# A change to a kernel

A Trainium2 kernel in Tile for eight cores. Each change is traced through the code before it is run; then its result is given, and at the end why.

## The inputs

From the reference program:

~~~python
kernel_name = 'mk_macaron_d2_jaxref_r8_78617c'
~~~

The reference program's inputs, by name, type and shape, before any split over the cores:

~~~text
L0_attn_x: bfloat16 [8, 512, 128]
L0_attn_Wq: bfloat16 [128, 128]
L0_attn_bq: bfloat16 [128]
L0_attn_Wk: bfloat16 [128, 128]
L0_attn_bk: bfloat16 [128]
L0_attn_Wv: bfloat16 [128, 128]
L0_attn_bv: bfloat16 [128]
L0_attn_Wo: bfloat16 [128, 128]
L0_attn_bo: bfloat16 [128]
L0_ffn_W1: bfloat16 [8, 128, 512]
L0_ffn_b1: bfloat16 [8, 512]
L0_ffn_W2: bfloat16 [8, 512, 128]
L0_ffn_b2: bfloat16 [8, 128]
L0_ffn_Wr: bfloat16 [128, 8]
L0_ffn_br: bfloat16 [8]
L1_attn_Wq: bfloat16 [128, 128]
L1_attn_Wk: bfloat16 [128, 128]
L1_attn_Wv: bfloat16 [128, 128]
L1_attn_Wo: bfloat16 [128, 128]
L1_ffn_router_w: bfloat16 [16, 128]
L1_ffn_router_b: bfloat16 [16]
L1_ffn_w1: bfloat16 [16, 128, 512]
L1_ffn_b1: bfloat16 [16, 512]
L1_ffn_w2: bfloat16 [16, 512, 128]
L1_ffn_b2: bfloat16 [16, 128]
~~~

## The kernel

This version passes the check below.

~~~python
import numpy as np
import concourse.bass as bass
from concourse import mybir
BF = mybir.dt.bfloat16
F32 = mybir.dt.float32
F16 = mybir.dt.float16
ACT = mybir.ActivationFunctionType
ALU = mybir.AluOpType
PSUM = bass.MemoryType.PSUM
AX = mybir.AxisListType
def input_shard_spec():
    return {"L0_attn_x": (("core_a", "core_b", "hbm"), None, None)}
def _consts():
    import ml_dtypes
    bf = ml_dtypes.bfloat16
    p = np.arange(128)
    c = {}
    c["identf"] = np.eye(128, dtype=np.float32)
    c["identb"] = np.eye(128).astype(bf)
    rot = np.zeros((128, 128), np.float32)
    for o in range(128):
        if o % 8 < 4:
            rot[o + 4, o] = -1.0
        else:
            rot[o - 4, o] = 1.0
    c["rot"] = rot.astype(bf)
    c["upper"] = (p[:, None] < p[None, :]).astype(bf)
    c["center"] = (np.eye(128) - 1.0 / 128).astype(bf)
    c["ones"] = np.ones((128, 128), bf)
    drop = np.eye(128, dtype=np.float32)
    drop[0, :] = -1.0
    drop[0, 0] = 0.0
    c["drop"] = drop.astype(bf)
    c["hmask"] = (p[:, None] // 8 == p[None, :] // 8).astype(np.float32)
    c["hmask16"] = (p[:, None] // 8 == np.arange(16)[None, :]).astype(np.float32)
    inv = 1.0 / 10000.0 ** (np.arange(0, 8, 2, dtype=np.float32) / np.float32(8))
    pos = (np.arange(2)[:, None, None] * 256 + np.arange(128)[None, None, :] * 2 + np.arange(2)[None, :, None]).reshape(-1).astype(np.float32)
    fr = pos[None, :] * inv[p % 4][:, None].astype(np.float32)
    c["cos"] = np.cos(fr).astype(np.float32)
    c["sin"] = np.sin(fr).astype(np.float32)
    c["before"] = np.broadcast_to(
        (np.arange(8)[None, :] < np.arange(8)[:, None]).astype(np.float32)[None], (128, 8, 8)
    ).copy()
    return c
def kernel(tc, ins, outs):
    nc = tc.nc
    out = outs[0]
    with (
        tc.tile_pool(name="const", bufs=1) as cp,
        tc.tile_pool(name="work", bufs=2) as wp,
        tc.tile_pool(name="h", bufs=5) as hp,
        tc.tile_pool(name="raw", bufs=1) as rp,
        tc.tile_pool(name="psA", bufs=2, space=PSUM) as psA,
        tc.tile_pool(name="psY", bufs=2, space=PSUM) as psY,
        tc.tile_pool(name="psB", bufs=2, space=PSUM) as psB,
    ):
        pid = nc.partition_id(engines=[mybir.EngineType.DVE])
        x = [cp.tile([128, 2, 128], F32, name=f"x{h}") for h in range(2)]
        xb = [cp.tile([128, 2, 128], BF, name=f"xb{h}") for h in range(2)]
        xin = ins["L0_attn_x"][0].rearrange("(h p i) d -> h p i d", h=2, i=2)
        nc.sync.dma_start(out=xb[0][:], in_=xin[0])
        nc.scalar.dma_start(out=xb[1][:], in_=xin[1])
        nc.scalar.preload_act_table(ACT.Gelu_apprx_tanh)
        K = {}
        for name, arr in _consts().items():
            h = nc.inline_tensor(arr, name="c_" + name)
            t = cp.tile(list(arr.shape), BF if arr.dtype != np.float32 else F32, name="k_" + name)
            K[name] = (t, h)
        def cload(eng, *names):
            for n in names:
                t, h = K[n]
                eng.dma_start(out=t[:], in_=h[:])
        def load(eng, shape, src, name, dt=BF):
            t = cp.tile(shape, dt, name=name)
            eng.dma_start(out=t[:], in_=src)
            return t
        def bcast_load(eng, ap1d, n, name):
            return load(eng, [128, n], ap1d.unsqueeze(0).broadcast_to([128, n]), name)
        cload(nc.scalar, "drop", "identf")
        b1s = {}
        b1s[0] = load(nc.scalar, [1, 8, 512], ins["L0_ffn_b1"].rearrange("(o e) f -> o e f", o=1), "b1s0")
        Wr0b = load(nc.gpsimd, [128, 8], ins["L0_ffn_Wr"][:, :], "Wr0b")
        Wr0r = bcast_load(nc.gpsimd, ins["L0_ffn_Wr"][0, :], 8, "Wr0r")
        br0 = load(nc.gpsimd, [1, 8], ins["L0_ffn_br"].rearrange("(o e) -> o e", o=1), "br0")
        b20 = load(nc.scalar, [8, 128], ins["L0_ffn_b2"][:, :], "b20")
        W1r, W1, W2 = {}, {}, {}
        for l, E in ((0, 8), (1, 16)):
            W1r[l] = [cp.tile([128, 2, 512], BF, name=f"W1r_{l}_{e}", tag=f"W1r_{e}") for e in range(E // 2)]
            W1[l] = [cp.tile([128, 4, 128], F16, name=f"W1_{l}_{e}") for e in range(E)]
            W2[l] = [cp.tile([128, 2, 4, 128], BF, name=f"W2_{l}_{e}") for e in range(E // 2)]
        def load_ffn(l, E, w1, w2):
            for e in range(E // 2):
                nc.sync.dma_start(out=W1r[l][e][:], in_=w1[2 * e : 2 * e + 2].rearrange("e d f -> d e f"))
                nc.sync.dma_start(
                    out=W2[l][e][:], in_=w2[2 * e : 2 * e + 2].rearrange("e (p c) d -> p e c d", c=4)
                )
        load_ffn(0, 8, ins["L0_ffn_W1"], ins["L0_ffn_W2"])
        cload(nc.sync, "identb", "rot", "ones")
        aw = {}
        def load_attn(l):
            for n in "kqvo":
                aw[l + n] = load(nc.sync, [128, 128], ins[f"{l}_attn_W{n}"][:, :], f"{l}W{n}n")
        load_attn("L0")
        bqk = cp.tile([128, 2], BF, name="bqk")
        nc.sync.dma_start(out=bqk[:, 0:1], in_=ins["L0_attn_bq"][:].rearrange("(p o) -> p o", o=1))
        nc.sync.dma_start(out=bqk[:, 1:2], in_=ins["L0_attn_bk"][:].rearrange("(p o) -> p o", o=1))
        cload(nc.sync, "cos", "sin", "hmask16")
        bv = bcast_load(nc.sync, ins["L0_attn_bv"][:], 128, "bv")
        bo = bcast_load(nc.sync, ins["L0_attn_bo"][:], 128, "bo")
        Wr1n = load(nc.sync, [16, 128], ins["L1_ffn_router_w"][:, :], "Wr1n")
        br1 = load(nc.sync, [1, 16], ins["L1_ffn_router_b"].rearrange("(o e) -> o e", o=1), "br1")
        b1s[1] = load(nc.sync, [1, 16, 512], ins["L1_ffn_b1"].rearrange("(o e) f -> o e f", o=1), "b1s1")
        b21 = load(nc.sync, [16, 128], ins["L1_ffn_b2"][:, :], "b21")
        load_ffn(1, 16, ins["L1_ffn_w1"], ins["L1_ffn_w2"])
        load_attn("L1")
        cload(nc.sync, "center", "hmask", "upper", "before")
        identf, identb = K["identf"][0], K["identb"][0]
        hm, hm16, ones, rot = K["hmask"][0], K["hmask16"][0], K["ones"][0], K["rot"][0]
        upper, before = K["upper"][0], K["before"][0]
        neghalf = cp.tile([128, 2], F32, name="neghalf")
        nc.gpsimd.memset(neghalf[:], -0.5)
        dummy = cp.tile([128, 128], BF, name="dummy")
        nc.vector.memset(dummy[:], 0.0)
        Wr0 = cp.tile([128, 8], F32, name="Wr0")
        Wr1 = cp.tile([128, 16], F32, name="Wr1")
        bcol = cp.tile([128, 4], F32, name="bcol")
        bf_sel = cp.tile([128, 8], F32, name="bf_sel")
        vaug = [cp.tile([128, 2, 16, 9], BF, name=f"vaug{h}") for h in range(2)]
        qr = [cp.tile([128, 256], F16, name=f"qr{h}") for h in range(2)]
        kr = [cp.tile([128, 256], F16, name=f"kr{h}") for h in range(2)]
        kms = [cp.tile([128, 16, 256], F16, name=f"kms{h}") for h in range(2)]
        def mm(o, l, r, start, stop):
            nc.tensor.matmul(o, lhsT=l, rhs=r, start=start, stop=stop, skip_group_check=True)
        def warm(n):
            wt = psA.tile([128, 4, 256], F32, name="warm", tag="up")
            for j in range(n):
                mm(wt[:, j % 4, 0:128], dummy[:], dummy[:], True, True)
        def big(shape, name):
            return psB.tile(shape, F32, name=name, tag="ps")
        def prep_w1(l, e, on_act=False):
            ps = big([128, 512], "w1ps")
            mm(ps[:], K["drop"][0][:], W1r[l][e // 2][:, e % 2, :], True, True)
            o, i = W1[l][e][:].rearrange("d c p -> d p c"), ps[:].rearrange("d (p c) -> d p c", c=4)
            if on_act:
                nc.scalar.copy(out=o, in_=i)
            else:
                nc.vector.tensor_copy(out=o, in_=i)
            nc.gpsimd.tensor_copy(
                out=W1[l][e][0:1], in_=b1s[l][:, e, :].rearrange("o (p c) -> o c p", c=4)
            )
        def stats(src, h):
            st = wp.tile([128, 2, 6], F32, name="st")
            mv = wp.tile([128, 2, 2], F32, name="mv")
            for i in range(2):
                nc.vector.bn_stats(out=st[:, i, :], in_=src[h][:, i, :])
            for i in range(2):
                nc.vector.bn_aggr(out=mv[:, i, :], in_=st[:, i, :])
            rstd = wp.tile([128, 2], F32, name="rstd", bufs=4)
            ve = wp.tile([128, 2], F32, name="ve", bufs=4)
            nc.vector.tensor_scalar_add(ve[:], mv[:, :, 1], 1e-5)
            nc.gpsimd.tensor_tensor(out=rstd[:], in0=ve[:], in1=neghalf[:], op=ALU.pow)
            return mv, rstd
        def ln(h, drop, res, src=None, slack=1):
            src = src or x
            mv, rstd = stats(src, h)
            yield
            xn = wp.tile([128, 2, 128], F32, name="xn")
            for i in range(2):
                nc.vector.tensor_scalar(
                    out=xn[:, i, :], in0=src[h][:, i, :], scalar1=mv[:, i, 0:1], scalar2=rstd[:, i : i + 1],
                    op0=ALU.subtract, op1=ALU.mult,
                )
            if drop:
                nc.vector.memset(xn[:, :, 0:1], 1.0)
            for _ in range(1 + slack):
                yield
            ps = psB.tile([128, 256], F32, name="xnps", tag="ps")
            for i in range(2):
                nc.tensor.transpose(ps[:, i * 128 : (i + 1) * 128], xn[:, i, :], identf[:])
            xnT = wp.tile([128, 256], F16, name="xnT", bufs=4)
            nc.vector.tensor_copy(out=xnT[:], in_=ps[:])
            if drop:
                xnTf = wp.tile([128, 256], F32, name="xnTf", bufs=4)
                nc.vector.tensor_copy(out=xnTf[:], in_=ps[:])
                res["xnTf"] = xnTf
            res["xnT"] = xnT
            yield
        def new_pair(E):
            mask = wp.tile([128, 2, 2, E], F32, name=f"mask{E}")
            g = wp.tile([128, 2, 2, E], F32, name=f"g{E}")
            return {"mask": mask, "g": g}
        def route(Wr, E, res, pair=None, h=0):
            yield
            lp = psB.tile([128, 2, E], F32, name="lp", tag="ps")
            for i in range(2):
                mm(lp[:, i, :], res["xnTf"][:, i * 128 : (i + 1) * 128], Wr[:], True, True)
            m8 = wp.tile([128, 2, 8], F32, name="m8")
            for i in range(2):
                nc.vector.max(out=m8[:, i, :], in_=lp[:, i, :])
            s = wp.tile([128, 2], F32, name="msum")
            nc.vector.tensor_add(s[:], m8[:, :, 0], m8[:, :, 1])
            z = wp.tile([128, 2, E], F32, name=f"z{E}")
            nc.vector.scalar_tensor_tensor(
                out=z[:], in0=s[:].unsqueeze(2).broadcast_to([128, 2, E]), scalar=-0.5, in1=lp[:],
                op0=ALU.mult, op1=ALU.add,
            )
            if pair is None:
                pair = new_pair(E)
            mask, g = pair["mask"][:, h], pair["g"][:, h]
            nc.vector.tensor_tensor(out=mask, in0=lp[:], in1=m8[:, :, 1:2].broadcast_to([128, 2, E]), op=ALU.is_ge)
            if E == 16:
                rs = wp.tile([128, 16], BF, name="rs", bufs=4)
                nc.vector.tensor_add(rs[:], mask[:, 0], mask[:, 1])
                res["rs"] = rs
            yield
            th = wp.tile([128, 2, E], F32, name=f"th{E}")
            nc.scalar.activation(th[:], z[:], ACT.Tanh)
            yield
            hfac = 0.25 if E == 8 else 0.5
            nc.vector.scalar_tensor_tensor(out=g, in0=th[:], scalar=1.0, in1=mask, op0=ALU.add, op1=ALU.mult)
            nc.vector.tensor_scalar(out=g, in0=g, scalar1=hfac, scalar2=None, op0=ALU.mult)
            res["g"] = g
        def add_b2(h, E, res, b2):
            g = res["gate"]
            gp = psB.tile([E, 2, 128], F32, name="gp", tag="ps")
            for i in range(2):
                nc.tensor.transpose(gp[:, i, :], g[:, i, :], identf[:])
            gT = wp.tile([E, 2, 128], BF, name=f"gT{E}")
            nc.vector.tensor_copy(out=gT[:], in_=gp[:])
            yield
            yield
            bp = psB.tile([128, 2, 128], F32, name="bp", tag="ps")
            for i in range(2):
                mm(bp[:, i, :], gT[:, i, :], b2[:], i == 0, True)
            nc.vector.tensor_add(x[h][:], x[h][:], bp[:])
            res["left"] -= 1
            yield
        side = []
        def step():
            for gen in list(side):
                try:
                    next(gen)
                except StopIteration:
                    side.remove(gen)
        def ensure(cond):
            n = 0
            while not cond():
                step()
                n += 1
                assert n < 200
        def seq(*gens):
            for gen in gens:
                yield from gen
        def lazy(f):
            yield from f()
        def until(cond):
            while not cond():
                yield
        def done(res):
            return lambda: res.get("left", 1) == 0
        def wait(n):
            for _ in range(n):
                yield
        def run(gen):
            for _ in gen:
                pass
        pend = []
        LAG = 2
        def job(up, down):
            pend.append((down, up()))
            if len(pend) > LAG:
                d, a = pend.pop(0)
                d(a)
            step()
        def flush():
            while pend:
                d, a = pend.pop(0)
                d(a)
                step()
        def late_accs(h, res):
            ys = res["ys"]
            yield from until(lambda: "gate" in res)
            if not ys:
                return
            xp = wp.tile([128, 2, 128], F32, name="xp")
            first = True
            for e in sorted(ys):
                yr = ys[e]
                gs = res["gate"][:, :, e : e + 1].broadcast_to([128, 2, 128])
                if first:
                    nc.gpsimd.tensor_tensor(out=xp[:], in0=yr[:], in1=gs, op=ALU.mult)
                else:
                    nc.gpsimd.tensor_tensor(out=yr[:], in0=yr[:], in1=gs, op=ALU.mult)
                    nc.gpsimd.tensor_tensor(out=xp[:], in0=xp[:], in1=yr[:], op=ALU.add)
                first = False
                yield
            yield
            yield
            nc.vector.tensor_add(x[h][:], x[h][:], xp[:])
            res["left"] -= len(ys)
        def ffn_jobs(l, E, h, res, func, before=None):
            ys = res["ys"] = {}
            res["left"] = E + 1
            side.append(late_accs(h, res))
            def mk(e):
                def up():
                    ps = psA.tile([128, 4, 256], F32, name="up", tag="up")
                    for c in range(4):
                        mm(ps[:, c, :], W1[l][e][:, c, :], res["xnT"][:], True, True)
                    hT = hp.tile([128, 4, 256], F16, name="hT")
                    nc.scalar.activation(hT[:], ps[:], func)
                    if before:
                        before(e)
                    return hT
                def down(hT):
                    y = psY.tile([128, 2, 128], F32, name="y", tag="y")
                    for c in range(4):
                        for i in range(2):
                            mm(
                                y[:, i, :], hT[:, c, i * 128 : (i + 1) * 128], W2[l][e // 2][:, e % 2, c, :],
                                c == 0 and i == 0, c == 3,
                            )
                    if "gate" not in res:
                        yr = rp.tile([128, 2, 128], F32, name=f"yr{e}")
                        nc.vector.tensor_copy(out=yr[:], in_=y[:])
                        ys[e] = yr
                    else:
                        for i in range(2):
                            nc.vector.scalar_tensor_tensor(
                                out=x[h][:, i, :], in0=y[:, i, :], scalar=res["gate"][:, i, e : e + 1],
                                in1=x[h][:, i, :], op0=ALU.mult, op1=ALU.add,
                            )
                        res["left"] -= 1
                return up, down
            for e in range(E):
                job(*mk(e))
        def ffn0_gate(h, res):
            yield from route(Wr0, 8, res)
            res["gate"] = res["g"]
            yield
            yield
            yield from until(lambda: "left" in res)
            yield from add_b2(h, 8, res, b20)
        GT = ACT.Gelu_apprx_tanh
        WT = {}
        def transpose_w(src, name, rhs=None, center=False):
            ps = psB.tile([128, 128], F32, name="wps", tag="ps")
            mm(ps[:], src[:], (rhs or identb)[:], True, True)
            t = cp.tile([128, 128], BF, name=name)
            nc.vector.tensor_copy(out=t[:], in_=ps[:])
            WT[name] = t
        def attn_weights():
            bps = psB.tile([128, 4], F32, name="bps", tag="ps")
            mm(bps[:, 0:2], rot[:], bqk[:], True, True)
            nc.vector.tensor_copy(out=bcol[:, 0:2], in_=bqk[:])
            nc.vector.tensor_copy(out=bcol[:, 2:4], in_=bps[:, 0:2])
            yield
            for n in "kqvo":
                transpose_w(aw["L0" + n], "L0" + n)
                yield
                if n in "qk":
                    transpose_w(aw["L0" + n], "L0r" + n, rot)
                    yield
        kqv = cp.tile([128, 384], BF, name="kqv")
        def l1_weights():
            transpose_w(aw["L1o"], "L1o")
            yield
            for j, n in enumerate("kqv"):
                transpose_w(aw["L1" + n], "L1" + n)
                yield
                yield
                cps = psB.tile([128, 128], F32, name="cwps", tag="ps")
                mm(cps[:], K["center"][0][:], WT["L1" + n][:], True, True)
                nc.vector.tensor_copy(out=kqv[:, j * 128 : (j + 1) * 128], in_=cps[:])
                yield
        def l1_router():
            wr1p = psB.tile([128, 16], BF, name="wr1p", tag="ps")
            nc.tensor.transpose(wr1p[:], Wr1n[:], identb[:16, :16])
            Wr1T = cp.tile([128, 16], BF, name="Wr1T")
            nc.vector.tensor_copy(out=Wr1T[:], in_=wr1p[:])
            yield
            yield
            wr1q = psB.tile([128, 16], F32, name="wr1q", tag="ps")
            mm(wr1q[:], K["drop"][0][:], Wr1T[:], True, True)
            nc.vector.tensor_copy(out=Wr1[:], in_=wr1q[:])
            nc.vector.tensor_copy(out=Wr1[0:1, :], in_=br1[:])
            nc.vector.tensor_copy(out=bf_sel[:], in_=before[:, bass.ds(pid, 1), :].rearrange("p a r -> p (a r)"))
            yield
        def rope(h, n, res):
            xnT = res["xnT"]
            hs = slice(h * 256, (h + 1) * 256)
            jj = "qk".index(n)
            pa = big([128, 2, 256], "pa")
            mm(pa[:, 0, :], WT["L0" + n][:], xnT[:], True, True)
            mm(pa[:, 1, :], WT["L0r" + n][:], xnT[:], True, True)
            ta = wp.tile([128, 256], F32, name="ta")
            tb = wp.tile([128, 256], F32, name="tb")
            nc.vector.scalar_tensor_tensor(
                out=ta[:], in0=pa[:, 0, :], scalar=bcol[:, jj : jj + 1], in1=K["cos"][0][:, hs],
                op0=ALU.add, op1=ALU.mult,
            )
            nc.vector.scalar_tensor_tensor(
                out=tb[:], in0=pa[:, 1, :], scalar=bcol[:, 2 + jj : 3 + jj], in1=K["sin"][0][:, hs],
                op0=ALU.add, op1=ALU.mult,
            )
            nc.vector.tensor_add((qr if n == "q" else kr)[h][:], ta[:], tb[:])
        def attn_v(h, res):
            vp = psB.tile([128, 2, 128], F32, name="vp", tag="ps")
            for i in range(2):
                mm(vp[:, i, :], res["xnT"][:, i * 128 : (i + 1) * 128], WT["L0v"][:], True, True)
            for i in range(2):
                nc.vector.tensor_tensor(
                    out=vaug[h][:, i, :, 0:8], in0=vp[:, i, :].rearrange("p (h d) -> p h d", d=8),
                    in1=bv[:].rearrange("p (h d) -> p h d", d=8), op=ALU.add,
                )
        def attn_prep(h, res):
            yield from ln(h, False, res)
            rope(h, "k", res)
            if h == 0:
                rope(h, "q", res)
                yield
                mask_keys(h, 2)
                attn_v(h, res)
                res["prep"] = True
                yield
            else:
                yield
                mask_keys(h, 4)
                attn_v(h, res)
                res["prep"] = True
                yield
                yield
                yield
                rope(h, "q", res)
                yield
        scale = float(1.0 / np.sqrt(np.float32(8.0)))
        def add_proj(h, oT, W):
            pp = psB.tile([128, 2, 128], F32, name="pp", tag="ps")
            for i in range(2):
                mm(pp[:, i, :], oT[:, i * 128 : (i + 1) * 128], W, True, True)
            nc.vector.tensor_add(x[h][:], x[h][:], pp[:])
        def flip(o, name, copy):
            oTp = psB.tile([128, 256], BF, name="oTp", tag="ps")
            for i in range(2):
                nc.tensor.transpose(oTp[:, i * 128 : (i + 1) * 128], o[:, i, :], identb[:])
            oT = wp.tile([128, 256], BF, name="oT")
            copy(oT[:], oTp[:])
            return oT
        def vcopy(o, i):
            nc.vector.tensor_copy(out=o, in_=i)
        def scopy(o, i):
            nc.scalar.copy(out=o, in_=i)
        avs = {}
        avleft = [16, 16]
        masked = [0, 0]
        def mask_keys(h, upto):
            while masked[h] < min(upto, 16):
                hd = masked[h]
                nc.vector.tensor_scalar_mul(kms[h][:, hd, :], kr[h][:], hm16[:, hd : hd + 1])
                masked[h] += 1
        def attn_jobs(h, kh):
            def mk(b):
                def up():
                    if kh == 0 and b == 0:
                        av_new = psY.tile([128, 2, 16, 9], F32, name="av", tag="y")
                        avs[h] = av_new
                    mask_keys(kh, 2 * b + 4 + min(b, 4))
                    sp = psA.tile([128, 2, 2, 256], F32, name="sp", tag="up")
                    for u in range(2):
                        for c in range(2):
                            mm(
                                sp[:, u, c, :], kms[kh][:, 2 * b + u, c * 128 : (c + 1) * 128], qr[h][:], True, True
                            )
                    pT = hp.tile([128, 2, 2, 256], BF, name="pT", tag="hT")
                    nc.scalar.activation(pT[:], sp[:], ACT.Exp, scale=scale)
                    return pT
                def down(pT):
                    av = avs[h]
                    for u in range(2):
                        for c in range(2):
                            for i in range(2):
                                mm(
                                    av[:, i, 2 * b + u, :], pT[:, u, c, i * 128 : (i + 1) * 128],
                                    vaug[kh][:, c, 2 * b + u, :],
                                    kh == 0 and b == 0 and u == 0 and c == 0 and i == 0, kh == 1 and c == 1,
                                )
                    avleft[h] -= 1
                return up, down
            for b in range(8):
                job(*mk(b))
        def attn_out(h, slack=0):
            yield from until(lambda: avleft[h] == 0)
            av = avs[h]
            o = wp.tile([128, 2, 128], BF, name="o")
            rec = wp.tile([128, 2, 16], F32, name="rec")
            nc.vector.reciprocal(rec[:], av[:, :, :, 8])
            for i in range(2):
                nc.vector.tensor_tensor(
                    out=o[:, i, :].rearrange("p (h d) -> p h d", d=8), in0=av[:, i, :, 0:8],
                    in1=rec[:, i, :].unsqueeze(2).broadcast_to([128, 16, 8]), op=ALU.mult,
                )
            nc.vector.tensor_tensor(
                out=x[h][:], in0=x[h][:], in1=bo[:].unsqueeze(1).broadcast_to([128, 2, 128]), op=ALU.add
            )
            for _ in range(1 + slack):
                yield
            oT = flip(o, "oT", vcopy)
            for _ in range(1 + slack):
                yield
            add_proj(h, oT, WT["L0o"][:])
        def ffn1_gates(ra, rb, pair):
            E = 16
            yield from until(lambda: "rs" in ra and "rs" in rb)
            yield
            yield
            cps = psB.tile([128, 3, E], F32, name="cps", tag="ps")
            mm(cps[:, 0, :], ones[:], ra["rs"][:], True, False)
            mm(cps[:, 0, :], ones[:], rb["rs"][:], False, True)
            mm(cps[:, 1, :], upper[:], ra["rs"][:], True, True)
            mm(cps[:, 2, :], ones[:], ra["rs"][:], True, False)
            mm(cps[:, 2, :], upper[:], rb["rs"][:], False, True)
            mine = wp.tile([128, 3, E], F32, name="mine")
            nc.vector.tensor_copy(out=mine[:], in_=cps[:])
            every = wp.tile([128, 8, E], F32, name="every")
            with tc.collective(replica_groups=[list(range(8))], shared_outs=[every[:]], sems=1) as cc:
                (recv,) = cc.sems
                cc.remote_dma_broadcast_einops(every[:], mine[:, 0, :], remote_sem=recv, repeat="R p f -> S p R f")
                cc.wait_inc(recv, 16, acquire=[every[:]])
            yield
            yield
            yield
            ev2 = wp.tile([128, 8, E], F32, name="ev2")
            nc.vector.tensor_tensor(
                out=ev2[:], in0=every[:], in1=bf_sel[:].unsqueeze(2).broadcast_to([128, 8, E]), op=ALU.mult
            )
            base = wp.tile([128, E], F32, name="base")
            nc.vector.tensor_reduce(out=base[:], in_=ev2[:].rearrange("p r e -> p e r"), axis=AX.X, op=ALU.add)
            pos = wp.tile([128, 2, 2, E], F32, name="pos")
            nc.vector.tensor_tensor(
                out=pos[:, :, 0, :], in0=mine[:, 1:3, :], in1=base[:].unsqueeze(1).broadcast_to([128, 2, E]), op=ALU.add
            )
            nc.vector.tensor_add(pos[:, :, 1, :], pos[:, :, 0, :], pair["mask"][:, :, 0, :])
            yield from until(lambda: "g" in ra and "g" in rb)
            gk = wp.tile([128, 2, 2, E], F32, name="gk")
            nc.vector.scalar_tensor_tensor(
                out=gk[:], in0=pos[:], scalar=640.0, in1=pair["g"][:], op0=ALU.is_lt, op1=ALU.mult
            )
            den = wp.tile([128, 4], F32, name="den")
            nc.vector.tensor_reduce(out=den[:], in_=gk[:].rearrange("p h i e -> p (h i) e"), axis=AX.X, op=ALU.add)
            nc.vector.tensor_scalar(out=den[:], in0=den[:], scalar1=1e-9, scalar2=2.0, op0=ALU.add, op1=ALU.mult)
            rd = wp.tile([128, 4], F32, name="rd")
            nc.vector.reciprocal(rd[:], den[:])
            nc.vector.tensor_tensor(
                out=gk[:].rearrange("p h i e -> p (h i) e"), in0=gk[:].rearrange("p h i e -> p (h i) e"),
                in1=rd[:].unsqueeze(2).broadcast_to([128, 4, E]), op=ALU.mult,
            )
            ra["gate"] = gk[:, 0]
            rb["gate"] = gk[:, 1]
            yield
            yield
            yield
            for h, r in enumerate((ra, rb)):
                yield from until(lambda: "left" in r)
                yield from add_b2(h, E, r, b21)
        kq = [cp.tile([128, 2, 256], BF, name=f"kq{h}") for h in range(2)]
        mx = [cp.tile([128, 2, 256], F32, name=f"mx{h}") for h in range(2)]
        ex = [cp.tile([128, 2, 256], F32, name=f"ex{h}") for h in range(2)]
        v1 = [cp.tile([128, 2, 128], BF, name=f"v1_{h}") for h in range(2)]
        def lin_flip(h, copy):
            ps = psB.tile([128, 256], F32, name="xps", tag="ps")
            for i in range(2):
                nc.tensor.transpose(ps[:, i * 128 : (i + 1) * 128], x[h][:, i, :], identf[:])
            xT = wp.tile([128, 256], F16, name="xT")
            copy(xT[:], ps[:])
            return xT
        def lin_early(h):
            yield
            yield
            mv, rstd = stats(x, h)
            xT = lin_flip(h, vcopy)
            yield
            yield
            for i in range(2):
                ps = big([128, 384], "kqvp")
                mm(ps[:], xT[:, i * 128 : (i + 1) * 128], kqv[:], True, True)
                r = rstd[:, i : i + 1]
                nc.vector.tensor_scalar(
                    out=ex[h][:, i, :], in0=ps[:, 0:256], scalar1=0.0, scalar2=r, op0=ALU.min, op1=ALU.mult
                )
                nc.vector.tensor_scalar(
                    out=mx[h][:, i, :], in0=ps[:, 0:256], scalar1=0.0, scalar2=r, op0=ALU.max, op1=ALU.mult
                )
                nc.vector.tensor_scalar(out=v1[h][:, i, :], in0=ps[:, 256:384], scalar1=r, scalar2=None, op0=ALU.mult)
                yield
        def lin_attention(r1A, r1B, pair):
            h = 1
            nc.scalar.preload_act_table(ACT.Exp)
            xT = lin_flip(h, scopy)
            mv, rstd = stats(x, h)
            nc.scalar.activation(ex[0][:], ex[0][:], ACT.Exp)
            ps = psA.tile([128, 2, 512], F32, name="kqvq", tag="up")
            for i in range(2):
                mm(ps[:, i, 0:384], xT[:, i * 128 : (i + 1) * 128], kqv[:], True, True)
            nc.vector.tensor_add(kq[0][:], ex[0][:], mx[0][:])
            kv = psY.tile([128, 2, 128], F32, name="kv", tag="y")
            def kvacc(h):
                for i in range(2):
                    mm(kv[:, 0, :], v1[h][:, i, :], kq[h][:, i, 0:128], h == 0 and i == 0, h == 1 and i == 1)
                    mm(kv[:, 1, :], ones[:], kq[h][:, i, 0:128], False, h == 1 and i == 1)
            kvacc(0)
            warm(8)
            for i in range(2):
                r = rstd[:, i : i + 1]
                nc.scalar.activation(ex[h][:, i, :], ps[:, i, 0:256], ACT.Exp, scale=r)
                nc.vector.tensor_scalar(
                    out=mx[h][:, i, :], in0=ps[:, i, 0:256], scalar1=0.0, scalar2=r, op0=ALU.max, op1=ALU.mult
                )
            for i in range(2):
                nc.scalar.activation(v1[h][:, i, :], ps[:, i, 256:384], ACT.Copy, scale=rstd[:, i : i + 1])
            for i in range(2):
                nc.vector.scalar_tensor_tensor(
                    out=kq[h][:, i, :], in0=ex[h][:, i, :], scalar=1.0, in1=mx[h][:, i, :], op0=ALU.min, op1=ALU.add
                )
            kvacc(1)
            nc.scalar.preload_act_table(ACT.Gelu)
            kvm = wp.tile([128, 128], BF, name="kvm")
            nc.vector.tensor_tensor(out=kvm[:], in0=kv[:, 0, :], in1=hm[:], op=ALU.mult)
            kwp = psB.tile([128, 128], F32, name="kwp", tag="ps")
            mm(kwp[:], kvm[:], WT["L1o"][:], True, True)
            kw = wp.tile([128, 128], BF, name="kw")
            scopy(kw[:], kwp[:])
            warm(14)
            def norm(h):
                q = kq[h][:, :, 128:256]
                pr = wp.tile([128, 2, 128], F32, name="pr")
                nc.vector.tensor_tensor(
                    out=pr[:], in0=q, in1=kv[:, 1, :].unsqueeze(1).broadcast_to([128, 2, 128]), op=ALU.mult
                )
                dn = wp.tile([128, 2, 16], F32, name="dn")
                nc.vector.tensor_reduce(
                    out=dn[:], in_=pr[:].rearrange("p i (h d) -> p i h d", d=8), axis=AX.X, op=ALU.add
                )
                yield
                nc.vector.tensor_scalar_add(dn[:], dn[:], 1e-6)
                nc.vector.reciprocal(dn[:], dn[:])
                qn = wp.tile([128, 2, 128], BF, name="qn")
                nc.vector.tensor_tensor(
                    out=qn[:].rearrange("p i (h d) -> p i h d", d=8), in0=q.rearrange("p i (h d) -> p i h d", d=8),
                    in1=dn[:].unsqueeze(3).broadcast_to([128, 2, 16, 8]), op=ALU.mult,
                )
                yield qn
            nA = norm(0)
            next(nA)
            qA = flip(next(nA), "qnT", scopy)
            warm(5)
            nB = norm(1)
            next(nB)
            add_proj(0, qA, kw[:])
            lnA = ln(0, True, r1A)
            next(lnA)
            warm(20)
            nBq = next(nB)
            run(lnA)
            warm(5)
            def rest():
                qB = flip(nBq, "qnT", scopy)
                yield
                add_proj(1, qB, kw[:])
                yield from ln(1, True, r1B)
                yield from route(Wr1, 16, r1B, pair, 1)
            side.append(rest())
            side.append(seq(wait(1), route(Wr1, 16, r1A, pair, 0)))
            side.append(ffn1_gates(r1A, r1B, pair))
        outv = out.rearrange("b (h p i) d -> h p b (i d)", h=2, i=2)
        def finish(h):
            xo = cp.tile([128, 256], BF, name=f"xo{h}")
            nc.vector.tensor_copy(out=xo[:], in_=x[h][:].rearrange("p i d -> p (i d)"))
            allx = cp.tile([128, 8, 256], BF, name=f"allx{h}")
            with tc.collective(replica_groups=[list(range(8))], shared_outs=[allx[:]], sems=1) as cc:
                (recv,) = cc.sems
                cc.remote_dma_broadcast_einops(allx[:], xo[:], remote_sem=recv, repeat="R p f -> S p R f")
                cc.wait_inc(recv, 16, acquire=[allx[:]])
            nc.sync.dma_start(out=outv[h], in_=allx[:])
            yield
        def w1_side(es):
            for e in es:
                prep_w1(1, e)
                yield
                if e % 2:
                    yield
        ET = mybir.EngineType
        with tc.manual_schedule(engines={ET.PE, ET.Activation, ET.DVE, ET.Pool}):
            rA, rB = {}, {}
            warm(34)
            run(ln(0, True, rA, xb))
            for h in range(2):
                nc.gpsimd.tensor_copy(out=x[h][:], in_=xb[h][:])
            for h in range(2):
                nc.gpsimd.memset(vaug[h][:], 1.0)
            warm(10)
            prep_w1(0, 0, True)
            warm(14)
            nc.vector.tensor_sub(Wr0[:], Wr0b[:], Wr0r[:])
            nc.vector.tensor_copy(out=Wr0[0:1, :], in_=br0[:])
            prep_w1(0, 1)
            side.append(seq(ffn0_gate(0, rA)))
            side.append(seq(ln(1, True, rB, xb), ffn0_gate(1, rB)))
            def before_up(e):
                if e + 2 < 8:
                    prep_w1(0, e + 2, e % 2 == 1)
            ffn_jobs(0, 8, 0, rA, GT, before=before_up)
            aA, aB = {}, {}
            side.append(attn_weights())
            side.append(seq(until(done(rA)), attn_prep(0, aA)))
            ffn_jobs(0, 8, 1, rB, GT)
            nc.scalar.preload_act_table(ACT.Exp)
            ensure(lambda: "prep" in aA)
            side.append(seq(until(done(rB)), attn_prep(1, aB)))
            attn_jobs(0, 0)
            ensure(lambda: "prep" in aB)
            side.append(seq(w1_side(range(0, 16)), l1_router()))
            attn_jobs(0, 1)
            rA, rB = {}, {}
            side.append(seq(attn_out(0, 1), ln(0, True, rA, slack=2), ffn0_gate(0, rA)))
            attn_jobs(1, 0)
            attn_jobs(1, 1)
            side.append(seq(attn_out(1), ln(1, True, rB), ffn0_gate(1, rB)))
            ensure(lambda: "xnT" in rA)
            ffn_jobs(0, 8, 0, rA, GT)
            ensure(lambda: "xnT" in rB)
            r1A, r1B = {}, {}
            pair = new_pair(16)
            side.append(seq(until(done(rA)), ln(0, True, r1A, slack=2), route(Wr1, 16, r1A, pair, 0)))
            ffn_jobs(0, 8, 1, rB, GT)
            side.append(seq(until(done(rB)), ln(1, True, r1B), route(Wr1, 16, r1B, pair, 1)))
            side.append(ffn1_gates(r1A, r1B, pair))
            ensure(lambda: "xnT" in r1A)
            side.append(l1_weights())
            ffn_jobs(1, 16, 0, r1A, ACT.Gelu)
            ensure(lambda: "xnT" in r1B)
            side.append(seq(until(done(r1A)), lin_early(0)))
            ffn_jobs(1, 16, 1, r1B, ACT.Gelu)
            flush()
            ensure(lambda: not side)
            q1A, q1B = {}, {}
            lin_attention(q1A, q1B, new_pair(16))
            ffn_jobs(1, 16, 0, q1A, ACT.Gelu)
            ensure(lambda: "xnT" in q1B)
            side.append(seq(until(done(q1A)), finish(0)))
            ffn_jobs(1, 16, 1, q1B, ACT.Gelu)
            flush()
            ensure(lambda: not side)
            run(finish(1))
~~~

## The check

Each version is built for the chip and then run in the instruction-level simulator with its race detector on. The run must end, and the outputs must be finite and agree with the reference within bounds. A version can fail by a data race, a semaphore race, a deadlock, NaN or inf, wrong values, a read of memory that it has not written, or a refusal by the build. The simulator fills memory that was never written with NaN and refuses most reads of bytes that still belong to an earlier tile. Tile gives a tile its slot at its first write; tiles of one tag take their slots in the order in which the code first writes them, while other ready work may be reordered; a deadlock over slots is found when the kernel is built.

## Change 1, to the kernel above

~~~diff
--- before.py
+++ after.py
@@ -430,9 +430,9 @@
                 res["prep"] = True
                 yield
                 yield
-                yield
                 rope(h, "q", res)
                 yield
+                yield from score_bound()
         scale = float(1.0 / np.sqrt(np.float32(8.0)))
         def add_proj(h, oT, W):
             pp = psB.tile([128, 2, 128], F32, name="pp", tag="ps")
@@ -450,6 +450,8 @@
             nc.vector.tensor_copy(out=o, in_=i)
         def scopy(o, i):
             nc.scalar.copy(out=o, in_=i)
+        shift = cp.tile([128, 1], F32, name="shift")
+        nc.vector.memset(shift[:], -6.0)
         avs = {}
         avleft = [16, 16]
         masked = [0, 0]
@@ -472,7 +474,7 @@
                                 sp[:, u, c, :], kms[kh][:, 2 * b + u, c * 128 : (c + 1) * 128], qr[h][:], True, True
                             )
                     pT = hp.tile([128, 2, 2, 256], BF, name="pT", tag="hT")
-                    nc.scalar.activation(pT[:], sp[:], ACT.Exp, scale=scale)
+                    nc.scalar.activation(pT[:], sp[:], ACT.Exp, scale=scale, bias=shift[:])
                     return pT
                 def down(pT):
                     av = avs[h]
@@ -488,6 +490,67 @@
                 return up, down
             for b in range(8):
                 job(*mk(b))
+        LIMIT = 48672.0
+        oslow = cp.tile([128, 2, 2, 128], BF, name="oslow")
+        hmb = cp.tile([128, 16], BF, name="hmb")
+        flag = cp.tile([128, 1], mybir.dt.int32, name="flag")
+        def score_bound():
+            nc.gpsimd.memset(oslow[:], 0.0)
+            nc.gpsimd.tensor_copy(out=hmb[:], in_=hm16[:])
+            peak = wp.tile([16, 2], F32, name="peak")
+            for j, r in enumerate((kr, qr)):
+                sq = wp.tile([128, 2, 256], BF, name="sq")
+                for h in range(2):
+                    nc.gpsimd.tensor_tensor(out=sq[:, h, :], in0=r[h][:], in1=r[h][:], op=ALU.mult)
+                yield
+                yield
+                ps = psB.tile([16, 512], F32, name="sqp", tag="ps")
+                mm(ps[:], hmb[:], sq[:].rearrange("p h t -> p (h t)"), True, True)
+                nc.vector.tensor_reduce(out=peak[:, j : j + 1], in_=ps[:], axis=AX.X, op=ALU.max)
+                yield
+            safe = wp.tile([16, 1], BF, name="safe")
+            prod = wp.tile([16, 1], F32, name="prod")
+            nc.vector.tensor_tensor(out=prod[:], in0=peak[:, 0:1], in1=peak[:, 1:2], op=ALU.mult)
+            nc.vector.tensor_scalar(out=safe[:], in0=prod[:], scalar1=LIMIT, scalar2=None, op0=ALU.is_le)
+            yield
+            cnt = psB.tile([128, 1], F32, name="cnt", tag="ps")
+            mm(cnt[:], ones[0:16, :], safe[:], True, True)
+            nc.vector.tensor_scalar(out=flag[:], in0=cnt[:], scalar1=15.5, scalar2=None, op0=ALU.is_lt)
+            flags["ready"] = True
+            yield
+        flags = {}
+        def exact_attention():
+            for h in range(2):
+                for hd in range(16):
+                    sp = psA.tile([128, 2, 512], F32, name="ssp", tag="up")
+                    for i in range(2):
+                        for kh in range(2):
+                            mm(
+                                sp[:, i, kh * 256 : (kh + 1) * 256], qr[h][:, i * 128 : (i + 1) * 128],
+                                kms[kh][:, hd, :], True, True,
+                            )
+                    nm = wp.tile([128, 2], F32, name="nm")
+                    nc.vector.tensor_reduce(out=nm[:], in_=sp[:], axis=AX.X, op=ALU.max)
+                    nc.vector.tensor_scalar(out=nm[:], in0=nm[:], scalar1=-scale, scalar2=None, op0=ALU.mult)
+                    pe = hp.tile([128, 2, 512], BF, name="pe", tag="pe", bufs=1)
+                    for i in range(2):
+                        nc.scalar.activation(pe[:, i, :], sp[:, i, :], ACT.Exp, scale=scale, bias=nm[:, i : i + 1])
+                    pp = psB.tile([128, 8, 128], BF, name="pep", tag="ps")
+                    for j in range(8):
+                        nc.tensor.transpose(pp[:, j, :], pe[:, j // 4, (j % 4) * 128 : (j % 4 + 1) * 128], identb[:])
+                    pT = hp.tile([128, 8, 128], BF, name="peT", tag="peT", bufs=1)
+                    nc.vector.tensor_copy(out=pT[:], in_=pp[:])
+                    ov = psB.tile([128, 2, 9], F32, name="ov", tag="ps")
+                    for j in range(8):
+                        mm(
+                            ov[:, j // 4, :], pT[:, j, :], vaug[j % 4 // 2][:, j % 2, hd, :], j % 4 == 0, j % 4 == 3
+                        )
+                    rc = wp.tile([128, 2], F32, name="rc")
+                    nc.vector.reciprocal(rc[:], ov[:, :, 8])
+                    nc.vector.tensor_tensor(
+                        out=oslow[:, h, :, hd * 8 : hd * 8 + 8], in0=ov[:, :, 0:8],
+                        in1=rc[:].unsqueeze(2).broadcast_to([128, 2, 8]), op=ALU.mult,
+                    )
         def attn_out(h, slack=0):
             yield from until(lambda: avleft[h] == 0)
             av = avs[h]
@@ -499,6 +562,9 @@
                     out=o[:, i, :].rearrange("p (h d) -> p h d", d=8), in0=av[:, i, :, 0:8],
                     in1=rec[:, i, :].unsqueeze(2).broadcast_to([128, 16, 8]), op=ALU.mult,
                 )
+            nc.vector.copy_predicated(
+                out=o[:], mask=flag[:].unsqueeze(2).broadcast_to([128, 2, 128]), data=oslow[:, h]
+            )
             nc.vector.tensor_tensor(
                 out=x[h][:], in0=x[h][:], in1=bo[:].unsqueeze(1).broadcast_to([128, 2, 128]), op=ALU.add
             )
@@ -721,6 +787,11 @@
             side.append(seq(w1_side(range(0, 16)), l1_router()))
             attn_jobs(0, 1)
             rA, rB = {}, {}
+            ensure(lambda: "ready" in flags)
+            mask_keys(1, 16)
+            unsafe = nc.values_load(flag[0:1, 0:1], engines=[ET.PE, ET.Activation, ET.DVE])
+            with tc.If(unsafe != 0):
+                exact_attention()
             side.append(seq(attn_out(0, 1), ln(0, True, rA, slack=2), ffn0_gate(0, rA)))
             attn_jobs(1, 0)
             attn_jobs(1, 1)
~~~

### Trace

1. The diff, in order.
 - `attn_prep`, h=1: one `yield` before `rope(h, "q", res)` goes, and `yield from score_bound()` is appended.
 - `shift`: a const tile [128,1] F32, set to -6.0 on VectorE.
 - `attn_jobs`: the Exp takes `bias=shift[:]`.
 - New const tiles `oslow`, `hmb`, `flag`. `score_bound` uses work tags `sq`, `peak`, `safe`, `prod` and PSUM tag `ps`.
 - `exact_attention` uses PSUM tags `up` and `ps`, h-pool tags `pe` and `peT` (bufs=1), and work tags `nm`, `rc`.
 - `attn_out`: a `copy_predicated` into `o`.
 - Main body: `ensure`, `mask_keys(1, 16)`, `values_load` on three engines, and a `tc.If`.

2. Does the shorter wait before `rope(1, "q")` read anything too early? `rope` reads `res["xnT"]`, the L0 weights and `bcol`. All are written before `rope(h, "k", res)`, which uses the same kind of operands earlier in the same generator. The call comes one step earlier on `psB`, whose `pa` tile is written and read within one call. This closes.

3. Is `shift` written before its use, and does -6 change the result? `nc.vector.memset(shift[:], -6.0)` is written ahead of the scheduled region, and Tile tracks the dependency. ScalarE computes `func(scale * in + bias)`, and a [128,1] bias pointer is a legal operand. Every probability gains the factor e^-6. Column 8 of `vaug` is 1.0, so `av[..., 8]` carries the same factor and `rec` cancels it. Both key halves of a query use the same bias, so the accumulated sums stay consistent.

4. Names: `score_bound` and `flags` are defined after `attn_prep`, but as closures of `kernel`. The generator first runs inside `manual_schedule`, after `flags = {}`. No unbound name.

5. `score_bound` by hand. The Pool engine memsets `oslow` and copies `hm16` to `hmb` in BF16; both are SBUF only.
 - Trip j=0: `kr[0]` and `kr[1]` are squared into `sq` [128,2,256], both halves. The matmul has lhsT [128,16] and rhs [128,512], both BF16, and writes [16,512] F32, which is 2048 bytes, one bank. The reduce gives `peak[:, 0:1]`.
 - Trip j=1: the same with `qr`. `qr[1]` was written by `rope(h, "q", res)` just before, and `qr[0]`, `kr[0]` by `attn_prep(0)`, which `ensure(lambda: "prep" in aA)` passed.
 - `prod` reads both columns of `peak`, and both are written.
 - `cnt`: lhsT `ones[0:16, :]`, rhs `safe` [16,1], so every one of the 128 partitions gets the count of safe heads. With 16 safe, 16 < 15.5 is false and `flag` is 0.

6. Can the fast path overflow with `flag` 0? The bound is |q|²|k|² ≤ 48672, so |q·k| ≤ 220.6. Times 0.3536 that is 78. The exponent lies within -84..72, so exp stays within roughly 3e-37 to 2e31. FP32 and BF16 hold both, and 512 keys cannot overflow the sum.

7. `ensure(lambda: "ready" in flags)`: can it spin past 200? After `prep` for h=1 the generator needs a few yields for `rope` and about eight for `score_bound`. Eight of those steps run inside `attn_jobs(0, 1)`. Nothing in it waits on a condition, so it finishes.

8. PSUM room: `psA` has 2 slots of 4096 bytes (4 banks), `psY` 2, `psB` 2; 8 in all. `ssp` [128,2,512] F32 is 4096 bytes, `pep` [128,8,128] BF16 is 2048, `ov` 72. No slot grows.

9. SBUF space, in bytes per partition. Const is about 147520: the large parts are `W1` 24576, `W2` 24576, `W1r` 16384, `b1s` 24576, `kms` 16384, `allx` 8192. Work is about 30848 and `hT` 10240. `yr` at 16 tiles would be 16384. That makes 204992. The additions are `oslow` 1024, `sq` 2048, `pe` 2048, `peT` 2048, and small tiles about 416; some 7584. The sum is 212576 against about 212,800, a margin of only about 250.

10. Are there really 16 `yr` tiles? They are created only while `"gate" not in res`. In the first `ffn_jobs(1, 16, 0, ...)`, rB's last downs run in jobs 1 and 2. From there LayerNorm, `route` and `ffn1_gates` take about ten steps, so the gate appears near step 12. Job 12 pops e=9, so about ten or eleven `yr` names exist. The second pass counts alike. The true margin is therefore about 5 to 6 KiB, and step 9's figure was an upper bound. The space closes.

11. `exact_attention`, trip h=0, hd=0: `sp[:, i, kh*256:...]` has queries on partitions and 512 keys along the row. `kms[0]` is complete after `mask_keys(0, ...)` at b=7, and `kms[1]` after `mask_keys(1, 16)`. Two `start` matmuls share a bank, but each is a whole group, and the Trainium skill's PSUM page says the flag clears bits, not data. `nm` is -scale·max, giving a stable exp. Chunk j has i=j//4, half j%4//2, subchunk j%2, matching `vaug[j % 4 // 2][:, j % 2, hd, :]`. For `ov`, group i=0 ends at j=3 before j=4 starts. Last trip h=1, hd=15 writes columns 120..127 of `oslow[:, 1]`. All of this is right.

12. Does the branch cut into live state? At the `If`, `pend` holds two `pT` tiles and `avs[0]` is open in `psY`. The body uses only `psA`, `psB`, `pe`, `peT`, so the `av` bank keeps its bits. The earlier `sp` tiles are released by their Exp, already issued, so the slots of `up` come free without anything after the branch. With `pe` and `peT` at one buffer, each reader precedes the next writer in order. No cycle.

13. Do the engines of the branch match? The body has TensorE, ScalarE and VectorE work, the three in `values_load`. No Pool instruction or DMA is inside. Whether the builder takes `tc.If` within `manual_schedule`, or `!=` on the loaded value, is not shown on the printed lines.

14. `copy_predicated`: the mask [128,1] is unsqueezed to [128,1,1] and broadcast to [128,2,128], int32; `data=oslow[:, h]` is [128,2,128] BF16, as is `o`. All start at partition 0, so the quadrant hazard of the Trainium skill's VectorE page is not met. With the branch skipped, `oslow` holds the Pool zeros, so nothing unwritten is read. `o` is written by two `tensor_tensor` calls just before, and Tile orders the read-modify-write. `flip` comes after it.

15. Weighing: no certain fault was found. The riskiest new access is the read of `oslow` after a branch that may not have run; `nc.gpsimd.memset(oslow[:], 0.0)` closes it. The remaining risk is a builder refusal of the branch, or a fault in semaphores across it. The forecast is a pass.

Verdict before the run: it passes the check (chance of passing: 71 in 100).

### Result

The version passed the check.

## Why change 1 passed

A near version deadlocked:

~~~text
concourse.bass_interp.DeadlockException: Deadlock detected!
Tile pe_1204 (needed by I-1195, BassTileConditionalBlock from kernel.py::793) is waiting for a slot of tag 'hT' of pool 'h' (bufs=5); only 2 of that tag's slots are held (by pT_1147, pT_1169), but this control-flow block can't start until as many are free as its body uses.
If the tiles on a line above must be live at the same time, raise bufs= for their tag or give some of them another tag.
Core 0, ins I-2286, InstMatmult from kernel.py::133 deadlocked waiting for instruction I-1195, BassTileConditionalBlock from kernel.py::793 to start in instruction I-2286
[cut]
~~~

From that version to this one:

~~~diff
--- before.py
+++ after.py
@@ -533,5 +533,5 @@
                     nc.vector.tensor_reduce(out=nm[:], in_=sp[:], axis=AX.X, op=ALU.max)
                     nc.vector.tensor_scalar(out=nm[:], in0=nm[:], scalar1=-scale, scalar2=None, op0=ALU.mult)
-                    pe = hp.tile([128, 2, 512], BF, name="pe", tag="hT")
+                    pe = hp.tile([128, 2, 512], BF, name="pe", tag="pe", bufs=1)
                     for i in range(2):
                         nc.scalar.activation(pe[:, i, :], sp[:, i, :], ACT.Exp, scale=scale, bias=nm[:, i : i + 1])
@@ -539,5 +539,5 @@
                     for j in range(8):
                         nc.tensor.transpose(pp[:, j, :], pe[:, j // 4, (j % 4) * 128 : (j % 4 + 1) * 128], identb[:])
-                    pT = hp.tile([128, 8, 128], BF, name="peT", tag="hT")
+                    pT = hp.tile([128, 8, 128], BF, name="peT", tag="peT", bufs=1)
                     nc.vector.tensor_copy(out=pT[:], in_=pp[:])
                     ov = psB.tile([128, 2, 9], F32, name="ov", tag="ps")
~~~

The weakest place is the start of `with tc.If(unsafe != 0):`. At that point `pend` still holds two downs because `LAG = 2`, so two `pT` tiles of tag `hT` are live. Their last readers are `mm` calls in `down`, which the code issues only after the block.

The near version gave both body tiles `tag="hT"`. Its message states the rule: the block "can't start until as many are free as its body uses". Tag `hT` had `bufs=5`, with two slots held by `pT_1147` and `pT_1169`, and the three free slots were not enough. The matmul `I-2286` waited for block `I-1195`, while the block waited for slots. Likely `I-2286`, or a matmul queued behind it, is a reader that would have freed a `pT`; the message does not say which.

The passing version gives the tiles `tag="pe", bufs=1` and `tag="peT", bufs=1`. No tile outside the body holds either tag. The body's other tags do not trap it either: earlier `up` and `ps` tiles have readers issued before the block, `nm` and `rc` belong to the body, and the open `av` bank sits in `psY`, which the body does not use.

On a chip. No chip run of this version is shown, and a pass in the simulator leaves that open.

The trace in hindsight. The forecast was right. Step 12 decided it: it saw two live `pT` tiles and separate body tags. It missed the rule in the message that the block needs its slots free before it starts, and argued from reader and writer order instead. Step 15 ranked `oslow` as the riskiest access and passed over `hT`.

False: step 12, "the body uses only `psA`, `psB`, `pe`, `peT`"; it also allocates `nm` and `rc` from `wp`. Step 11's "complete after `mask_keys(0, ...)` at b=7" is true but late: the bound 2b+4+min(b,4) already reaches 16 at b=4.

Step 10's `yr` count was an estimate, and step 13 left the builder open. The pass settles that the space fits and the branch builds. Whether the body executed is not shown, so the pass does not vouch for its values.

To carry over. When a `tc.If` is added between pipelined jobs inside `manual_schedule`, list each tag its body allocates and check that enough slots can come free from readers issued before the block; tiles whose readers come after it keep their slots until then, so the other slots of a shared tag must cover what the body uses, or the body needs its own tag.
